# A change to a kernel

A Trainium2 kernel in raw Bass for eight cores. Each change is traced through the code before it is run; then its result is given, and at the end why.

## The inputs

From the reference program:

~~~python
kernel_name = 'mk_seq_postln_d1_jaxref_1024_e2a92d'
~~~

The reference program's inputs, by name, type and shape, before any split over the cores:

~~~text
L0_attn_x: float32 [1, 16384, 1024]
L0_attn_time_mix_k: float32 [1, 1, 1024]
L0_attn_time_mix_v: float32 [1, 1, 1024]
L0_attn_time_mix_r: float32 [1, 1, 1024]
L0_attn_time_decay: float32 [16, 64]
L0_attn_time_first: float32 [16, 64]
L0_attn_Wk: float32 [1024, 1024]
L0_attn_Wv: float32 [1024, 1024]
L0_attn_Wr: float32 [1024, 1024]
L0_attn_Wo: float32 [1024, 1024]
L0_attn_ln_g: float32 [1024]
L0_attn_ln_b: float32 [1024]
L0_ffn_gate_w: float32 [8, 1024]
L0_ffn_w_up: float32 [8, 2048, 1024]
L0_ffn_w_down: float32 [8, 1024, 2048]
L0_ffn_expert_bias: float32 [8]
~~~

## The kernel

This version passes the check below. Parts that the changes do not touch are left out, as marked.

~~~python
import contextlib
import numpy as np
import concourse.bass as bass
import concourse.mybir as mybir
from concourse.bass_utils import run_bass_kernel_spmd
F32 = mybir.dt.float32
BF16 = mybir.dt.bfloat16
I32 = mybir.dt.int32
U8 = mybir.dt.uint8
AF = mybir.ActivationFunctionType
ALU = mybir.AluOpType
AX = mybir.AxisListType
NCORES = 8
C = 1024
KC = 8
TC = 2048
WARM = 512
TT = 512
NT = 1 + TC // TT
# ... lines 20 to 46 left out
class Signal:
    def __init__(self, sem, known):
        self.sem = sem
# ... lines 50 to 52 left out
    def up(self, *event, step=1):
        self.n += step
        self.found[event] = self.n
        return self.sem, step
    def at(self, *event):
        return self.known[event] if self.known is not None else 1
def view(t, first, *dims, partitions=128):
# ... lines 60 to 70 stand in the diff
def build_once(known):
    nc = bass.Bass("TRN2", target_bir_lowering=False)
    xt_d = nc.dram_tensor("xt", [NT, 128, KC * (TT + 1)], F32, kind="ExternalInput").ap()
    xr_d = nc.dram_tensor("xr", [TC, C], F32, kind="ExternalInput").ap()
    wk_d = nc.dram_tensor("wk", [128, KC * C], F32, kind="ExternalInput").ap()
# ... lines 76 to 82 left out
    x1_d = nc.dram_tensor("x1", [TC, C], BF16, kind="Internal").ap()
    y_d = nc.dram_tensor("y", [NBLK * 128, C], BF16, kind="Internal").ap()
    st = contextlib.ExitStack()
    with st:
        def sb(name, shape, dt):
            return st.enter_context(nc.sbuf_tensor(name, shape, dt))
        W8 = sb("W8", [128, NSLOT * QE * 2], U8)
        XTN = KC * (TT + 1)
# ... lines 91 to 95 left out
        SMALL = sb("SMALL", [128, 96], F32)
# ... lines 97 to 111 left out
        RT = sb("RT", [128, 320], F32)
        EX = sb("EX", [128, 112], F32)
# ... lines 114 to 125 left out
        SL = 2 * QE
# ... lines 127 to 133 left out
        ZX = W8[:, 5 * SL:6 * SL].bitcast(F32).rearrange("p (j c) -> p j c", j=4)
        X1B = W8[:, 6 * SL:6 * SL + 8192].bitcast(BF16).rearrange("p (n c) -> p n c", n=4)
        GT = W8[:, 6 * SL + 8192:6 * SL + 12288].bitcast(F32).rearrange("p (k t) -> p k t", k=KC)
# ... lines 137 to 157 left out
        U = [st.enter_context(nc.psum_tensor(f"U{i}", [128, 1024], F32)) for i in range(4)]
        P = [U[i // 2][:, (i % 2) * 512:(i % 2) * 512 + 512] for i in range(8)]
        PB = [p.bitcast(BF16) for p in P]
        sg = {s: Signal(st.enter_context(nc.semaphore(s)), known and known[s]) for s in SIGNALS}
        sem = {s: st.enter_context(nc.semaphore(s)) for s in LOADS}
# ... lines 163 to 166 left out
        xrsem = [sem["d_xr0"], sem["d_xr1"], sem["d_xr2"], sem["d_xr3"]]
        def up(name, *event):
            return sg[name].up(*event)
        def at(name, *event):
            return sg[name].sem, sg[name].at(*event)
        def down_bank(n, half, b):
            return 5 + (4 * n + 2 * half + b) % 3
        V, S, T_, G, SY = nc.vector, nc.scalar, nc.tensor, nc.gpsimd, nc.sync
        blk = st.enter_context(nc.Block())
        LAST = NT - 1
        @blk.tensor
        def _(eng):
            def project(bank, w, x, mc):
                for kc in range(KC):
                    ins = T_.matmul(P[bank], w[:, kc, mc * 128:(mc + 1) * 128], x[:, kc, :],
                                    start=(kc == 0), stop=(kc == KC - 1))
                return ins
            def gate_round(t, m, bank):
                j, half = divmod(m, 2)
                eng.wait_ge(*at("a_x1", t, j))
                for i in range(4):
                    k = half * 4 + i
                    ins = T_.transpose(P[bank][:, i * 128:(i + 1) * 128],
# ... lines 190 to 196 stand in the diff
                for k in range(KC):
                    ins = T_.matmul(P[7][:, j * 8:(j + 1) * 8], GT[:, k, :],
                                    c("gate", k * 8, k * 8 + 8),
                                    start=(k == 0), stop=(k == KC - 1))
                ins.then_inc(*up("p_logit", t, j))
            def rank(t):
                eng.wait_ge(*at("v_pre", t))
                eng.wait_ge(*at("a_score", t))
                T_.matmul(P[7][:, 64:96], TRI, BOTH[:, :], start=True, stop=False)
                T_.matmul(P[7][:, 64:96], ONEB, PRE[:, :], start=False, stop=True
                          ).then_inc(*up("p_rank", t))
            def tokens(t):
                eng.wait_ge(*at("v_hot", t, "s"))
                for i in range(8):
                    ins = T_.matmul(P[1][:, 0:256], HIGH[:, i * 128:(i + 1) * 128], LOW[:, i, :],
                                    start=(i == 0), stop=(i == 7))
                ins.then_inc(*up("p_tok", t))
            def fold(mc):
                if mc == 0:
                    eng.wait_ge(sem["d_wo"], 16)
                    eng.wait_ge(*at("v_gb"))
                if mc < 4:
                    for kc in (2 * mc, 2 * mc + 1):
                        for n in range(2):
                            ins = T_.matmul(P[6 + n], GB[:, kc, :], WOS[:, kc, n * 512:(n + 1) * 512],
# ... lines 222 to 224 left out
                elif mc in (5, 6):
                    eng.wait_ge(*at("a_setup", "sums" if mc == 5 else "mean"))
                    for n in range(2):
                        ins = T_.matmul(P[6 + n], PICKG if mc == 5 else PICKB, SUMS[:, n * 512:(n + 1) * 512],
                                        start=True, stop=True)
                    ins.then_inc(*up("p_setup", "g" if mc == 5 else "b"))
            def attention(t):
                b = t % 2
                for mc in range(KC):
                    if mc == 0:
                        eng.wait_ge(sem["d_wk"], 16)
# ... lines 236 to 238 left out
                    if mc >= 2:
                        eng.wait_ge(*at("a_k", t, mc - 2))
                    elif t > 0:
                        eng.wait_ge(*at("a_k", t - 1, KC - 2 + mc))
# ... lines 243 to 245 left out
                    if mc == 0:
                        eng.wait_ge(sem["d_wv"], 16)
# ... lines 248 to 255 left out
                    if t > 0:
                        if mc == 0:
                            eng.wait_ge(sem["d_wr"], 16)
                            eng.wait_ge(*at("v_mixr", t, KC - 1))
                        if mc >= 2:
                            eng.wait_ge(*at("v_o", t, mc - 2))
                        if t > 1 and mc == 0:
                            eng.wait_ge(*at("v_z", t - 1, 3))
# ... lines 264 to 277 stand in the diff
                if t == 1:
                    eng.wait_ge(sem["d_cstb"], 16)
                for j in range(4):
                    for i, src in enumerate((O, OSQ)):
                        for kc in range(KC):
                            ins = T_.matmul(P[0][:, 2 * j + i:2 * j + i + 1],
# ... lines 284 to 286 left out
            def out_proj(t):
                if t == 1:
                    eng.wait_ge(*at("v_wo", KC - 1))
                for j in range(4):
                    if j >= 2:
                        eng.wait_ge(*at("v_z", t, j - 2))
                    for n in range(2):
                        for kc in range(KC):
                            ins = T_.matmul(P[2 + 2 * (j % 2) + n], O[:, kc, j * 128:(j + 1) * 128],
                                            WOT[:, kc, n * 512:(n + 1) * 512],
                                            start=(kc == 0), stop=(kc == KC - 1))
                    ins.then_inc(*up("p_wo", t, j))
# ... lines 299 to 307 stand in the diff
            rank(LAST - 1)
# ... lines 309 to 315 stand in the diff
                    eng.wait_ge(*at("v_st", LAST, "mean"))
                gate_round(LAST, m, bank)
                if m in (3, 5, 7):
                    logits(LAST, m // 2 - 1)
            logits(LAST, 3)
            tokens(LAST - 1)
            rank(LAST)
            T_.matmul(P[6][:, 0:8], ONEB, CUM[:, :], start=True, stop=True
                      ).then_inc(*up("p_count", 0))
            eng.wait_ge(*at("v_tok", LAST - 1))
            tokens(LAST)
            eng.wait_ge(*at("v_tab", "hot"))
            eng.wait_ge(*at("v_tab", "tok"))
            T_.matmul(P[0][:, 64:64 + NBLK], TOK[:, :], ONEHOT[:, :], start=True, stop=True
                      ).then_inc(*up("p_count", 2))
            T_.matmul(P[6][:, 16:16 + NBLK], c("erow"), ONEHOT[:, :], start=True, stop=True
# ... lines 332 to 344 left out
            def up_half(n, half):
# ... lines 346 to 348 left out
                for j in range(4 * half, 4 * half + 4):
# ... lines 350 to 353 left out
                    for hb in (2 * j, 2 * j + 1):
                        for k in range(KC):
                            ins = T_.matmul(P[j % 4][:, 256 * (hb % 2):256 * (hb % 2) + 256],
# ... lines 357 to 359 left out
            def down_half(n, half):
                w = weights(n, 2 + half).rearrange("p (k m) -> p k m", k=HC)
                for b in range(2):
                    if 4 * n + 2 * half + b >= 3:
                        eng.wait_ge(*at("v_yb", 4 * n + 2 * half + b - 3))
                    for k in range(HC):
                        ins = T_.matmul(P[down_bank(n, half, b)], HT[n % 2][:, k, b * 128:(b + 1) * 128],
# ... lines 367 to 383 left out
        def _(eng):
            def mix(t, kc, name, dst, tm):
# ... lines 386 to 389 left out
                V.scalar_tensor_tensor(dst[t % 2][:, kc, :], D[kc % 2], c(tm, kc, kc + 1),
                                       XT[:, kc, 0:TT], ALU.mult, ALU.add
                                       ).then_inc(*up(name, t, kc))
            def mixes(t, kc, which):
                if "k" in which:
                    mix(t, kc, "v_mixk", MK, "tmk")
                if "v" in which:
                    mix(t, kc, "v_mixv", MV, "tmv")
                if "r" in which and t > 0:
                    mix(t, kc, "v_mixr", MR, "tmr")
# ... lines 400 to 409 stand in the diff
                    eng.wait_ge(*at("v_state", t - 1, mc))
# ... lines 411 to 417 stand in the diff
                              ).then_inc(*up("v_state", t, mc))
# ... lines 419 to 425 stand in the diff
                        eng.wait_ge(*at("p_wo", t - 1, 3))
                    eng.wait_ge(*at("v_wkv", t, mc))
# ... lines 428 to 433 stand in the diff
                for kc in range(KC):
                    V.scalar_tensor_tensor(WOT[:, kc, :], WOS[:, kc, :], c("g", kc, kc + 1), MEANW,
                                           ALU.mult, ALU.subtract).then_inc(*up("v_wo", kc))
            MEAN, MSQ, VAR, STD, RSTD0 = [SMALL[:, 4 * i:4 * i + 4] for i in range(5)]
            def norm0(t):
                eng.wait_ge(*at("p_stat", t))
                V.tensor_scalar(MEAN, view(U[0], 0, [2, 4]), 1.0 / C, None, ALU.mult
                                ).then_inc(*up("v_st", t, "m"))
                V.tensor_scalar(VAR, view(U[0], 1, [2, 4]), 1.0 / C, LN_EPS, ALU.mult, ALU.add
# ... lines 443 to 447 left out
                eng.wait_ge(*at("a_root", t, "o"))
                V.reciprocal(RSTD0, STD).then_inc(*up("v_st", t, "r"))
                eng.wait_ge(*at("v_st", t, "r"))
            def zed(t, j):
                eng.wait_ge(*at("p_wo", t, j))
                eng.wait_ge(*at("g_x", t, j))
                V.scalar_tensor_tensor(ZX[:, j, :], U[1 + j % 2][:, :], RSTD0[:, j:j + 1], ZX[:, j, :],
                                       ALU.mult, ALU.add, accum_out=SMALL[:, 32 + j:33 + j]
                                       ).then_inc(*up("v_z", t, j))
            def norm1(t, j):
                s_, ss, mean, var, std, rstd, nmr, sq = [SMALL[:, 32 + 4 * i + j:33 + 4 * i + j]
# ... lines 459 to 461 left out
                eng.wait_ge(*at("a_sq", t, j))
                eng.wait_ge(*at("v_ln", t, j, "m"))
                V.tensor_tensor(sq, mean, mean, ALU.mult).then_inc(*up("v_ln", t, j, "sq"))
                V.tensor_scalar(var, ss, 1.0 / C, LN_EPS, ALU.mult, ALU.add
# ... lines 466 to 468 left out
            def norm1b(t, j):
                s_, ss, mean, var, std, rstd, nmr, sq = [SMALL[:, 32 + 4 * i + j:33 + 4 * i + j]
                                                         for i in range(8)]
                eng.wait_ge(*at("a_root", t, j))
# ... lines 473 to 476 left out
            SC = RT[:, 0:32]
            BI, EQ, PR, B2, DD, TM, TN = [RT[:, 32 * i:32 * i + 32] for i in range(1, 8)]
            M1, F1 = RT[:, 256:260], RT[:, 260:264]
            def by_e(a):
                return a.rearrange("p (j e) -> p j e", j=4)
            def spread(a, first, n=NE, j=4):
                return view(a, first, [1, j], [0, n])
            def top(t, src, dst, n):
                V.tensor_reduce(M1, by_e(src), AX.X, ALU.max).then_inc(*up("v_mask", t, n, "max"))
                eng.wait_ge(*at("v_mask", t, n, "max"))
                V.tensor_tensor(by_e(EQ), by_e(src), spread(RT, 256), ALU.is_equal
# ... lines 488 to 491 left out
                V.tensor_reduce(F1, by_e(PR), AX.X, ALU.max).then_inc(*up("v_mask", t, n, "first"))
                eng.wait_ge(*at("v_mask", t, n, "first"))
                V.tensor_tensor(by_e(dst), by_e(PR), spread(RT, 260), ALU.is_equal
                                ).then_inc(*up("v_mask", t, n, "one"))
                eng.wait_ge(*at("v_mask", t, n, "one"))
            def masks(t):
                q = (t - 1) * 32
                eng.wait_ge(*at("a_score", t))
                V.tensor_tensor(BI, SC, c("eb"), ALU.add).then_inc(*up("v_mask", t, "b"))
                eng.wait_ge(*at("v_mask", t, "b"))
                top(t, BI, MASK1[:, q:q + 32], 1)
                V.scalar_tensor_tensor(B2, MASK1[:, q:q + 32], NEG, BI, ALU.mult, ALU.add
                                       ).then_inc(*up("v_mask", t, "b2"))
                eng.wait_ge(*at("v_mask", t, "b2"))
                top(t, B2, MASK2[:, q:q + 32], 2)
                if t > 1:
                    eng.wait_ge(*at("p_rank", t - 1))
                V.tensor_tensor(BOTH[:, :], MASK1[:, q:q + 32], MASK2[:, q:q + 32], ALU.add
                                ).then_inc(*up("v_mask", t, "both"))
                V.tensor_copy(PRE[:, 0:8], CUM[:, :]).then_inc(*up("v_mask", t, "p0"))
                eng.wait_ge(*at("v_mask", t, "p0"))
                for j in range(1, 5):
                    dst = PRE[:, 8 * j:8 * j + 8] if j < 4 else CUM[:, :]
                    ins = V.tensor_tensor(dst, PRE[:, 8 * j - 8:8 * j], BOTH[:, 8 * j - 8:8 * j],
                                          ALU.add)
                    if j < 4:
                        ins.then_inc(*up("v_mask", t, "p", j))
# ... lines 519 to 535 stand in the diff
                    eng.wait_ge(*at("v_dst", t, "m", i))
                    V.tensor_reduce(d[:, 4 * t - 4:4 * t], by_e(tmp), AX.X, ALU.add
                                    ).then_inc(*up("v_dst", t, "s", i))
                for i, d in enumerate((D1, D2)):
                    eng.wait_ge(*at("v_dst", t, "s", i))
                    V.tensor_copy(LOI[:, 4 * i:4 * i + 4], d[:, 4 * t - 4:4 * t]
                                  ).then_inc(*up("v_dst", t, "i", i))
                eng.wait_ge(*at("v_dst", t, "i", 1))
                V.tensor_scalar(LOI[:, 8:16], LOI[:, 0:8], 127, None, ALU.bitwise_and
                                ).then_inc(*up("v_dst", t, "and"))
                eng.wait_ge(*at("v_dst", t, "and"))
                V.tensor_copy(HILO[:, 0:8], LOI[:, 8:16]).then_inc(*up("v_dst", t, "lo"))
                eng.wait_ge(*at("v_dst", t, "lo"))
                for i, d in enumerate((D1, D2)):
                    V.tensor_tensor(HILO[:, 8 + 4 * i:12 + 4 * i], d[:, 4 * t - 4:4 * t],
                                    HILO[:, 4 * i:4 * i + 4], ALU.subtract).then_inc(*up("v_dst", t, "hi", i))
                iota = view(CONST, CST["iota"][0], [0, 8], [1, 128])
                if t > 1:
                    eng.wait_ge(*at("p_tok", t - 1))
                V.tensor_tensor(LOW[:, :, 128:256], iota, view(HILO, 0, [1, 8], [0, 128]), ALU.is_equal
                                ).then_inc(*up("v_hot", t, "lo"))
                eng.wait_ge(*at("v_dst", t, "hi", 1))
                V.scalar_tensor_tensor(view(HIGH, 0, [128, 8], [1, 128]), iota, 128.0,
                                       view(HILO, 8, [1, 8], [0, 128]), ALU.mult, ALU.is_equal
                                       ).then_inc(*up("v_hot", t, "hi"))
                eng.wait_ge(*at("v_hot", t, "lo"))
                V.tensor_scalar(LOW[:, :, 0:128], LOW[:, :, 128:256], c("p"), None, ALU.mult
                                ).then_inc(*up("v_hot", t, "p"))
                eng.wait_ge(*at("v_hot", t, "p"))
                for i in range(2):
                    V.tensor_tensor(LOW[:, 4 * i:4 * i + 4, 128:256], LOW[:, 4 * i:4 * i + 4, 128:256],
                                    view(CONST, CST["sub"][0] + 4 * t - 4, [1, 4], [0, 128]), ALU.mult
                                    ).then_inc(*up("v_hot", t, "s") if i else up("v_hot", t, "s0"))
            def add_tokens(t):
                eng.wait_ge(*at("p_tok", t))
                if t == 1:
                    V.tensor_copy(TOKS[:, :], P[1][:, 0:256]).then_inc(*up("v_tok", t))
                else:
                    eng.wait_ge(*at("v_tok", t - 1))
                    V.tensor_tensor(TOKS[:, :], TOKS[:, :], P[1][:, 0:256], ALU.add
                                    ).then_inc(*up("v_tok", t))
            V.memset(ONES, 1.0).then_inc(*up("v_set", 0))
            V.memset(CUM[:, :], 0.0).then_inc(*up("v_set", 1))
            V.memset(EX[:, 16:17], float(NPAIR)).then_inc(*up("v_set", 2))
            eng.wait_ge(*at("v_set", 1))
            eng.wait_ge(sem["d_cst"], 16)
            for kc in range(KC):
                V.tensor_scalar(GB[:, kc, 0:64], ONES[:, 0:64], c("g", kc, kc + 1), None, ALU.mult
                                ).then_inc(*up("v_set", "g", kc))
                V.tensor_scalar(GB[:, kc, 64:128], ONES[:, 0:64], c("b", kc, kc + 1), None, ALU.mult
                                ).then_inc(*up("v_set", "b", kc))
            V.tensor_scalar(PICKG, ONES, c("ident", 0, 1), 1.0 / C, ALU.mult, ALU.mult
                            ).then_inc(*up("v_set", "pickg"))
            V.tensor_scalar(PICKB, ONES, c("ident", 64, 65), None, ALU.mult).then_inc(*up("v_gb"))
            for kc in range(KC):
                mixes(0, kc, "kv")
            eng.wait_ge(*at("a_dec"))
            for mc in range(KC):
                chain(0, mc)
            for t in range(1, NT):
                for mc in range(KC):
# ... lines 597 to 606 stand in the diff
                zed(t, 0)
                zed(t, 1)
                norm1(t, 0)
                zed(t, 2)
                norm1b(t, 0)
                norm1(t, 1)
                zed(t, 3)
# ... lines 614 to 625 stand in the diff
            places(LAST)
# ... lines 627 to 633 stand in the diff
            eng.wait_ge(*at("v_tab", "over"))
            V.tensor_reduce(ex(PAIRS), K8, AX.X, ALU.add).then_inc(*up("v_tab", "pairs"))
            eng.wait_ge(*at("v_tab", "pairs"))
            V.tensor_tensor(K9, view(EX, PAIRS, [0, 8], [1, 9]),
                            view(CONST, CST["lt"][0], [9, 8], [1, 9]), ALU.mult
                            ).then_inc(*up("v_tab", "lt"))
# ... lines 640 to 650 stand in the diff
            V.scalar_tensor_tensor(LEFT, ex(SEL, 1), -2.0, c("j"), ALU.mult, ALU.add
                                   ).then_inc(*up("v_tab", "left"))
            V.scalar_tensor_tensor(AT, ex(SEL + 1, 1), 2.0, c("j1"), ALU.mult, ALU.add
                                   ).then_inc(*up("v_tab", "at"))
            eng.wait_ge(*at("v_tab", "at"))
            V.scalar_tensor_tensor(PLACE, LEFT, 0.0, AT, ALU.is_lt, ALU.mult).then_inc(*up("v_tab", "place"))
            eng.wait_ge(*at("v_tab", "place"))
            V.tensor_scalar(ONEHOT[:, :], c("iota1"), PLACE, None, ALU.is_equal
                            ).then_inc(*up("v_tab", "hot"))
            add_tokens(LAST)
# ... lines 661 to 666 stand in the diff
            def pairs(first, a, b):
                return GROUP[:, first + a:first + b]
            FROM, SKIP, N = 0, NPAIR, NPAIR - 1
            V.tensor_copy(pairs(FROM, 0, NPAIR), view(U[3], 16, [2, NPAIR])).then_inc(*up("v_tab", "from"))
            eng.wait_ge(*at("v_tab", "from"))
            V.tensor_scalar(pairs(SKIP, 1, N), pairs(FROM, 1, N), 0.0, None, ALU.is_equal
                            ).then_inc(*up("v_tab", "empty"))
            V.tensor_tensor(RT[:, 1:SPLIT], pairs(FROM, 1, SPLIT), pairs(FROM, 0, SPLIT - 1), ALU.is_equal
                            ).then_inc(*up("v_tab", "again0"))
            V.tensor_tensor(RT[:, SPLIT:N], pairs(FROM, SPLIT, N), pairs(FROM, SPLIT + 1, NPAIR), ALU.is_equal
                            ).then_inc(*up("v_tab", "again1"))
            eng.wait_ge(*at("v_tab", "again1"))
            V.tensor_tensor(pairs(SKIP, 1, N), pairs(SKIP, 1, N), RT[:, 1:N], ALU.add).then_inc(*up("v_tab", "skip"))
            eng.wait_ge(*at("v_tab", "skip"))
            V.scalar_tensor_tensor(pairs(FROM, 1, N), pairs(SKIP, 1, N), 65536.0, pairs(FROM, 1, N),
                                   ALU.mult, ALU.add).then_inc(*up("v_tab", "row"))
            eng.wait_ge(*at("v_tab", "row"))
            V.tensor_tensor(WIDX[:, 16:16 * N].rearrange("p (n k) -> p n k", k=16),
                            view(GROUP, 1, [1, N - 1], [0, 16]),
                            view(CONST, CST["wrow"][0], [0, N - 1], [1, 16]), ALU.add
                            ).then_inc(*up("v_tab", "widx"))
            P8 = view(RT, 0, [8, NSUB], [1, 8])
            def tables():
                V.scalar_tensor_tensor(ex(BASE), ex(BEFORE), 256.0, c("e2k"), ALU.mult, ALU.subtract
                                       ).then_inc(*up("v_fin", "base"))
                eng.wait_ge(*at("v_fin", "base"))
            def positions(a, m, d, pi):
                V.tensor_tensor(P8, view(m, 0, [8, NSUB], [1, 8]), view(EX, BASE, [0, NSUB], [1, 8]), ALU.mult
                                ).then_inc(*up("v_fin", a, "x"))
                eng.wait_ge(*at("v_fin", a, "x"))
                V.tensor_reduce(RT[:, 128:128 + NSUB], P8, AX.X, ALU.add).then_inc(*up("v_fin", a, "base"))
                eng.wait_ge(*at("v_fin", a, "base"))
                V.tensor_tensor(pi[:, :], RT[:, 128:128 + NSUB], d[:, :], ALU.add
# ... lines 700 to 708 left out
            def rows_out(n, half, b):
# ... lines 710 to 713 left out
                V.tensor_copy(YB[blk % NYB][:, 512 * half:512 * half + 512], P[down_bank(n, half, b)]
# ... lines 715 to 733 left out
            eng.wait_ge(sem["d_x1in"], 32)
            def col(k, i):
                return LASTS[:, k * NSUB + i:k * NSUB + i + 1]
            def sum_a(i):
                eng.wait_ge(tsem[i], 32)
                V.scalar_tensor_tensor(OUT[:, i, :], YA[:, 2 * i, :], WW1[:, i:i + 1], X1L[i],
                                       ALU.mult, ALU.add).then_inc(*up("v_z1", i))
            def sum_b(i):
                eng.wait_ge(*at("v_z1", i))
                V.scalar_tensor_tensor(OUT[:, i, :], YA[:, 2 * i + 1, :], WW2[:, i:i + 1], OUT[:, i, :],
                                       ALU.mult, ALU.add, accum_out=col(0, i)
                                       ).then_inc(*up("v_z2", i))
            def moments(i):
                eng.wait_ge(*at("v_z2", i))
                V.tensor_scalar(col(2, i), col(0, i), 1.0 / C, None, ALU.mult
                                ).then_inc(*up("v_nm", i, "m"))
                eng.wait_ge(*at("v_nm", i, "m"))
                V.tensor_tensor(col(3, i), col(2, i), col(2, i), ALU.mult
                                ).then_inc(*up("v_nm", i, "sq"))
                eng.wait_ge(*at("a_ss", i))
                V.tensor_scalar(col(1, i), col(1, i), 1.0 / C, LN_EPS, ALU.mult, ALU.add
                                ).then_inc(*up("v_nm", i, "e"))
                eng.wait_ge(*at("v_nm", i, "e"))
                V.tensor_tensor(col(1, i), col(1, i), col(3, i), ALU.subtract
                                ).then_inc(*up("v_nm", i, "v"))
            def scales(i):
                eng.wait_ge(*at("a_sd", i))
                V.reciprocal(col(5, i), col(4, i)).then_inc(*up("v_nm", i, "r"))
                eng.wait_ge(*at("v_nm", i, "r"))
                V.scalar_tensor_tensor(col(3, i), col(2, i), -1.0, col(5, i), ALU.mult, ALU.mult
                                       ).then_inc(*up("v_nm", i, "n"))
# ... lines 765 to 774 left out
        def _(eng):
            STD = SMALL[:, 12:16]
            VAR = SMALL[:, 8:12]
            def k_copy(t, mc):
# ... lines 779 to 783 left out
                S.activation(KB[mc % 2], P[mc % 2], AF.Copy).then_inc(*up("a_k", t, mc))
            def o_square(t, mc):
# ... lines 786 to 788 left out
                S.activation(OSQ[:, mc, :], O[:, mc, :], AF.Square).then_inc(*up("a_osq", t, mc))
            def gate_copy(t, m, bank):
                half = m % 2
                eng.wait_ge(*at("p_round", t, m))
                if m >= 2:
                    eng.wait_ge(*at("p_logit", t, m // 2 - 1))
                elif t > 1:
                    eng.wait_ge(*at("p_logit", t - 1, 3))
                S.activation(GT[:, 4 * half:4 * half + 4, :].rearrange("p k t -> p (k t)"), P[bank],
                             AF.Copy).then_inc(*up("a_gt", t, m))
            def score(t):
                eng.wait_ge(*at("p_logit", t, 3))
                if t > 1:
                    eng.wait_ge(*at("v_mask", t - 1, "ww", 1))
                S.activation(RT[:, 0:32], U[3][:, 512:544], AF.Sigmoid).then_inc(*up("a_score", t))
            def small(k, j):
# ... lines 805 to 812 stand in the diff
                S.activation(small(4, j), small(3, j), AF.Sqrt).then_inc(*up("a_root", t, j))
# ... lines 814 to 821 stand in the diff
            S.activation(DEC[:, :], c("td"), AF.Exp).then_inc(*up("a_dec"))
            for mc in range(KC):
                k_copy(0, mc)
# ... lines 825 to 832 stand in the diff
                    if t == 1 and mc == 5:
                        eng.wait_ge(*at("p_setup", "g"))
                        S.activation(MEANW, U[3][:, :], AF.Copy).then_inc(*up("a_setup", "mean"))
# ... lines 836 to 848 stand in the diff
                square(t, 0)
                square(t, 1)
# ... lines 851 to 863 stand in the diff
                if j >= NRE:
                    eng.wait_ge(*at("v_h", n, j - NRE))
                elif n > 0:
                    eng.wait_ge(*at("v_h", n - 1, HC // 2 - NRE + j))
                S.activation(RE[j % NRE], P[j % 4], AF.Relu).then_inc(*up("a_relu", n, j))
            def rows_t(n, b):
# ... lines 870 to 873 left out
                S.activation(XTT[n % 2][:, :, b * 128:(b + 1) * 128],
# ... lines 875 to 886 left out
            for i in range(NSUB + 1):
                if i < NSUB:
                    eng.wait_ge(*at("v_z2", i))
                    S.activation(JUNK[:, 1024 * (i % 2):1024 * (i % 2) + 1024], OUT[:, i, :], AF.Square,
                                 accum_out=col(1, i)).then_inc(*up("a_ss", i))
                    eng.wait_ge(*at("v_nm", i, "v"))
                    S.activation(col(4, i), col(1, i), AF.Sqrt).then_inc(*up("a_sd", i))
                if i > 0:
                    eng.wait_ge(*at("v_nm", i - 1, "n"))
                    S.activation(OUT[:, i - 1, :], OUT[:, i - 1, :], AF.Identity, bias=col(3, i - 1),
                                 scale=col(5, i - 1)).then_inc(*up("a_out", i - 1))
        @blk.gpsimd
        def _(eng):
            def delta(t, kc):
                if kc == 0:
                    eng.wait_ge(sem["d_x"], 16 * (t + 1))
# ... lines 903 to 908 left out
                G.tensor_tensor(D[kc % 2], XT[:, kc, 1:TT + 1], XT[:, kc, 0:TT], ALU.subtract
                                ).then_inc(*up("g_d", t, kc))
            def residual(t, j):
                eng.wait_ge(xrsem[j], 16 * t)
# ... lines 913 to 918 stand in the diff
                            wx_d[row:row + 512, :].rearrange("(k p) c -> p k c", p=128)
                            ).then_inc(wsem[q], 16)
            def load(n, quarter):
                q = 4 * (n % 2) + quarter
                eng.wait_ge(*at(*(("p_up", n - 2, 3), ("p_up", n - 2, 7), ("p_dn", n - 2, 1, 0),
                       ("p_dn", n - 2, 1, 1))[quarter]))
                for k in range(4):
                    col = 16 * ORDER[n] + 4 * quarter + k
                    G.indirect_dma_start(SLOT[q][:, k * 2048:(k + 1) * 2048], None, wx_d,
# ... lines 928 to 930 left out
            def gather(n):
                for b in range(2):
# ... lines 933 to 936 left out
                    G.indirect_dma_start(XG[:, blk % RING, :], None, x1_d,
                                         bass.IndirectOffsetOnAxis(IDX[:, col:col + 1], 0)
                                         ).then_inc(gsem[blk % RING], 16)
            LAST_ROW = G.to_reg(NE * 16 * 128 - 1)
            G.dma_start(CONSTB[:, :], cstb_d).then_inc(sem["d_cstb"], 16)
            G.dma_start(WKT, wk_d.rearrange("p (k m) -> p k m", k=KC)).then_inc(sem["d_wk"], 16)
            G.dma_start(WVT, wv_d.rearrange("p (k m) -> p k m", k=KC)).then_inc(sem["d_wv"], 16)
            for kc in range(KC):
                delta(0, kc)
            G.dma_start(WRT, wr_d.rearrange("p (k m) -> p k m", k=KC)).then_inc(sem["d_wr"], 16)
            for kc in range(KC):
                delta(1, kc)
            for t in range(1, NT):
                for kc in range(KC):
                    if t + 1 < NT:
# ... lines 952 to 962 stand in the diff
            for n in range(2):
                gather(n)
            eng.wait_ge(*at("p_round", LAST, 7))
            preload(1, 1)
            eng.wait_ge(*at("p_tok", LAST))
            preload(1, 2)
            eng.wait_ge(*at("v_o", LAST, KC - 1))
# ... lines 970 to 985 left out
            G.dma_start(F8[:, 0:24576].bitcast(BF16).rearrange("p (n c) -> p n c", n=12),
                        x1_d[0:1536, :].rearrange("(n p) c -> p n c", p=128)).then_inc(sem["d_x1in"], 16)
            eng.wait_ge(*at("p_dn", NLIST - 2, 1, 1))
            G.dma_start(F8[:, 32768:40960].bitcast(BF16).rearrange("p (n c) -> p n c", n=4),
                        x1_d[1536:2048, :].rearrange("(n p) c -> p n c", p=128)).then_inc(sem["d_x1in"], 16)
# ... lines 991 to 994 left out
            for i in range(NSUB):
                for k, pi in enumerate((PI1, PI2)):
                    G.indirect_dma_start(YA[:, 2 * i + k, :], None, y_d,
# ... lines 998 to 1002 left out
        def _(eng):
            def x_load(t):
                SY.dma_start(XT, xt_d[t].rearrange("p (k t) -> p k t", k=KC)).then_inc(sem["d_x"], 16)
            SY.dma_start(CONST[:, :], cst_d).then_inc(sem["d_cst"], 16)
# ... lines 1007 to 1010 left out
            SY.dma_start(WOS, wo_d.rearrange("p (k m) -> p k m", k=KC)).then_inc(sem["d_wo"], 16)
# ... lines 1012 to 1014 left out
            x_load(2)
            for t in range(1, NT):
                for j in range(4):
                    if t == 1:
# ... lines 1019 to 1034 stand in the diff
                    eng.wait_ge(*at("v_yb", 4 * n + 2 + b))
                    SY.dma_start(y_d[place * 128:(place + 1) * 128, :], YB[blk % NYB]
                                 ).then_inc(ysem[blk % NYB], 16)
            for i in range(NSUB):
                eng.wait_ge(*at("a_out", i))
                SY.dma_start(out_d[i * 128:(i + 1) * 128, :], OUT[:, i, :]).then_inc(sem["d_out"], 16)
            eng.wait_ge(sem["d_out"], 16 * NSUB)
# ... lines 1042 to 1054 left out
def kernel(L0_attn_x, L0_attn_time_mix_k, L0_attn_time_mix_v, L0_attn_time_mix_r,
# ... lines 1056 to 1106 left out
    up = np.asarray(L0_ffn_w_up, np.float32).transpose(0, 2, 1)
# ... lines 1108 to 1118 left out
    for core in range(NCORES):
# ... lines 1120 to 1125 left out
        m["xt"] = np.stack([chunks(np.ascontiguousarray(xs[t * TT:t * TT + TT + 1].T))
# ... lines 1127 to 1133 left out
~~~

## The check

Each version is built for the chip and then run in the instruction-level simulator with its race detector on. The run must end, and the outputs must be finite and agree with the reference within bounds. A version can fail by a data race, a semaphore race, a deadlock, NaN or inf, wrong values, a read of memory that it has not written, or a refusal by the build. The simulator fills memory that was never written with NaN and refuses most reads of bytes that still belong to an earlier tile. The race detector takes semaphore waits and drains, with what follows from them, as order. Queue order serves between TensorE's matmuls and transposes, except in the row-tile case below; on another engine it does not order a compute instruction's write after an earlier compute instruction's read, whatever the distance. It also counts as data races, when nothing orders them, two engines on one PSUM bank and 32-partition quadrant, reads included; two matmuls from different row tiles of one tiling mode into one bank and quadrant; and two Pool instructions in which different Q7 cores both read or both write the same 16 partitions, the cores being counted from each operand's start partition. A wait on an engine's compute instruction covers its earlier compute instructions. Most reads of SBUF or PSUM bytes last written under another tensor's name are refused, padding included.

## Change 1, to the kernel above

~~~diff
--- before.py
+++ after.py
@@ -60,11 +60,11 @@
     return bass.AP(t, first, [[t.shape[1], partitions], *[list(d) for d in dims]])
 SIGNALS = ("p_k", "p_v", "p_r", "p_stat", "p_wo", "p_round", "p_logit", "p_rank", "p_setup", "p_count", "p_tok",
            "p_up", "p_dn", "p_xt",
-           "a_dec", "a_k", "a_osq", "a_cvec", "a_setup", "a_sq", "a_root", "a_x1b", "a_x1", "a_gt", "a_score",
+           "a_dec", "a_k", "a_osq", "a_cvec", "a_setup", "a_sq", "a_root", "a_x1", "a_gt", "a_score",
            "a_relu", "a_xt", "a_ss", "a_sd", "a_out",
            "v_tm", "v_mixk", "v_mixv", "v_mixr", "v_kv", "v_scan", "v_state", "v_wkv", "v_o",
            "v_gb", "v_wo", "v_st", "v_z", "v_ln", "v_mask", "v_pre", "v_dst", "v_hot", "v_tok", "v_tab", "v_fin", "v_h", "v_yb",
-           "v_z1", "v_z2", "v_nm", "v_set",
+           "v_z1", "v_z2", "v_gt", "v_nm", "v_set",
            "g_d", "g_x")
 LOADS = ("d_cst", "d_cstb", "d_wk", "d_wv", "d_wr", "d_wo", "d_x", "d_x1",
          "d_xr0", "d_xr1", "d_xr2", "d_xr3", "d_x1in", "d_out", "d_y")
@@ -190,7 +190,8 @@
                                        ZX[:, j, k * 128:(k + 1) * 128], IDF)
                 ins.then_inc(*up("p_round", t, m))
             def logits(t, j):
-                eng.wait_ge(*at("a_gt", t, 2 * j + 1))
+                eng.wait_ge(*at("a_gt", t, 2 * j))
+                eng.wait_ge(*at("v_gt" if t == LAST else "a_gt", t, 2 * j + 1))
                 if t > 1 and j == 0:
                     eng.wait_ge(*at("a_score", t - 1))
                     eng.wait_ge(*at("v_dst", t - 1, "d"))
@@ -264,14 +265,17 @@
                         project(4 + mc % 2, WRT, MR[b], mc).then_inc(*up("p_r", t, mc))
                     if t == 1:
                         fold(mc)
-                    if t > 1:
-                        if mc > 0:
-                            eng.wait_ge(*at("a_gt", t - 1, mc - 1))
-                        if mc in (2, 4, 6):
+                    if t > 1 and mc > 0:
+                        if mc > 1:
+                            eng.wait_ge(*at("a_gt", t - 1, mc - 2))
+                        if mc in (3, 5, 7):
                             logits(t - 1, mc // 2 - 1)
-                        gate_round(t - 1, mc, 6)
-                    if t > 2 and mc == 1:
+                        gate_round(t - 1, mc - 1, 6)
+                    if t > 2 and mc == 2:
                         rank(t - 2)
+                if t > 1:
+                    eng.wait_ge(*at("a_gt", t - 1, 6))
+                    gate_round(t - 1, 7, 6)
             def stats(t):
                 eng.wait_ge(*at("v_o", t, KC - 1))
                 eng.wait_ge(*at("a_osq", t, KC - 1))
@@ -299,9 +303,11 @@
             attention(0)
             for t in range(1, NT):
                 attention(t)
-                if t > 1:
+                if t == LAST:
                     logits(t - 1, 3)
                 stats(t)
+                if 1 < t < LAST:
+                    logits(t - 1, 3)
                 if t > 2:
                     tokens(t - 2)
                 out_proj(t)
@@ -309,7 +315,7 @@
             for m in range(8):
                 bank = (0, 2, 6)[m % 3]
                 if m >= 3:
-                    eng.wait_ge(*at("a_gt", LAST, m - 3))
+                    eng.wait_ge(*at("v_gt" if m % 2 == 0 else "a_gt", LAST, m - 3))
                 elif bank == 2:
                     eng.wait_ge(*at("v_z", LAST, 2))
                 elif bank == 0:
@@ -400,10 +406,11 @@
             def chain(t, mc):
                 i = mc % 2
                 nxt = t + 1 < NT
+                late = nxt and t > 0 and mc == KC - 1
                 eng.wait_ge(*at("p_v", t, mc))
                 eng.wait_ge(*at("a_k", t, mc))
                 V.tensor_tensor(KV[i], P[2 + i], KB[i], ALU.mult).then_inc(*up("v_kv", t, mc))
-                if nxt:
+                if nxt and not late:
                     mixes(t + 1, mc, "k")
                 eng.wait_ge(*at("v_kv", t, mc))
                 if t > 0:
@@ -411,7 +418,7 @@
                 V.tensor_tensor_scan(A[i], view(DEC, mc, [0, TT]), KV[i],
                                      STATE[:, mc:mc + 1] if t > 0 else 0.0, ALU.mult, ALU.add
                                      ).then_inc(*up("v_scan", t, mc))
-                if nxt:
+                if nxt and not late:
                     mixes(t + 1, mc, "v")
                 eng.wait_ge(*at("v_scan", t, mc))
                 V.tensor_copy(STATE[:, mc:mc + 1], A[i][:, TT - 1:TT]
@@ -419,7 +426,7 @@
                 if t > 0:
                     V.scalar_tensor_tensor(KV[i], KV[i], c("tf", mc, mc + 1), A[i], ALU.mult, ALU.add
                                            ).then_inc(*up("v_wkv", t, mc))
-                if nxt:
+                if nxt and not late:
                     mixes(t + 1, mc, "r")
                 if t > 0:
                     if t > 1 and mc == 0:
@@ -428,6 +435,8 @@
                     eng.wait_ge(*at("p_r", t, mc))
                     V.tensor_tensor(O[:, mc, :], P[4 + i], KV[i], ALU.mult
                                     ).then_inc(*up("v_o", t, mc))
+                if late:
+                    mixes(t + 1, mc, "kvr")
             def fold():
                 eng.wait_ge(*at("a_setup", "mean"))
                 eng.wait_ge(*at("p_setup", "b"))
@@ -519,17 +528,29 @@
                         eng.wait_ge(*at("v_mask", t, "p", j))
                     else:
                         ins.then_inc(*up("v_pre", t))
+                if t < LAST:
+                    weights_of(t)
+            def weights_of(t):
+                q = (t - 1) * 32
                 for i, (m, ww) in enumerate(((MASK1, WW1), (MASK2, WW2))):
                     V.tensor_tensor(TM, m[:, q:q + 32], SC, ALU.mult).then_inc(*up("v_mask", t, "w", i))
                     eng.wait_ge(*at("v_mask", t, "w", i))
                     V.tensor_reduce(ww[:, 4 * t - 4:4 * t], by_e(TM), AX.X, ALU.add
                                     ).then_inc(*up("v_mask", t, "ww", i))
                     eng.wait_ge(*at("v_mask", t, "ww", i))
-            def places(t):
-                q = (t - 1) * 32
+            def gate_half(m):
+                eng.wait_ge(*at("p_round", LAST, m))
+                eng.wait_ge(*at("p_logit", LAST if m > 1 else LAST - 1, m // 2 - 1 if m > 1 else 3))
+                V.tensor_copy(GT[:, 4:8, :].rearrange("p k t -> p (k t)"), P[(0, 2, 6)[m % 3]]
+                              ).then_inc(*up("v_gt", LAST, m))
+            def ranks(t):
                 eng.wait_ge(*at("p_rank", t))
                 V.tensor_tensor(DD, U[3][:, 512 + 64:512 + 96], c("ebase"), ALU.add
                                 ).then_inc(*up("v_dst", t, "d"))
+            def places(t):
+                q = (t - 1) * 32
+                if t != LAST - 1:
+                    ranks(t)
                 eng.wait_ge(*at("v_dst", t, "d"))
                 for i, (m, d, tmp) in enumerate(((MASK1, D1, TM), (MASK2, D2, TN))):
                     V.tensor_tensor(tmp, m[:, q:q + 32], DD, ALU.mult).then_inc(*up("v_dst", t, "m", i))
@@ -597,10 +618,10 @@
                     chain(t, mc)
                     if t == 1 and mc == 6:
                         fold()
-                    if mc == 1 and t > 2:
+                    if mc == 2 and t > 2:
                         places(t - 2)
                 norm0(t)
-                if t > 1:
+                if t == LAST:
                     masks(t - 1)
                 if t > 2:
                     add_tokens(t - 2)
@@ -614,12 +635,20 @@
                 norm1b(t, 1)
                 norm1(t, 2)
                 norm1b(t, 2)
+                if t == LAST:
+                    ranks(LAST - 1)
+                    gate_half(1)
                 norm1(t, 3)
                 norm1b(t, 3)
+                if t == LAST:
+                    gate_half(3)
+                if 1 < t < LAST:
+                    masks(t - 1)
             places(LAST - 1)
+            for m in (5, 7):
+                gate_half(m)
             masks(LAST)
             add_tokens(LAST - 1)
-            eng.wait_ge(*at("v_pre", LAST))
             ROWS, PAIRS, BEFORE, BASE, SEL = 0, 8, 17, 25, 33
             def ex(first, n=8):
                 return EX[:, first:first + n]
@@ -627,7 +656,7 @@
             eng.wait_ge(*at("p_count", 0))
             V.tensor_copy(ex(ROWS), P[6][:, 0:8]).then_inc(*up("v_tab", "n"))
             eng.wait_ge(*at("v_tab", "n"))
-            K8, K9 = view(RT, 0, [8, 8], [1, 8]), view(RT, 0, [9, 8], [1, 9])
+            K8, K9 = view(RT, 32, [8, 8], [1, 8]), view(RT, 32, [9, 8], [1, 9])
             V.tensor_tensor(K8, view(EX, ROWS, [1, 8], [0, 8]),
                             view(CONST, CST["k256"][0], [8, 8], [1, 8]), ALU.is_gt
                             ).then_inc(*up("v_tab", "over"))
@@ -640,11 +669,11 @@
             eng.wait_ge(*at("v_tab", "lt"))
             V.tensor_reduce(ex(BEFORE), K9, AX.X, ALU.add).then_inc(*up("v_tab", "before"))
             eng.wait_ge(*at("v_tab", "before"))
-            V.tensor_tensor(view(RT, 80, [8, 2], [1, 8]), view(EX, PAIRS, [9, 2], [1, 8]),
+            V.tensor_tensor(view(RT, 104, [8, 2], [1, 8]), view(EX, PAIRS, [9, 2], [1, 8]),
                             view(CONST, CST["eq"][0], [0, 2], [1, 8]), ALU.mult
                             ).then_inc(*up("v_tab", "mine"))
             eng.wait_ge(*at("v_tab", "mine"))
-            V.tensor_reduce(ex(SEL, 2), view(RT, 80, [8, 2], [1, 8]), AX.X, ALU.add
+            V.tensor_reduce(ex(SEL, 2), view(RT, 104, [8, 2], [1, 8]), AX.X, ALU.add
                             ).then_inc(*up("v_tab", "sel"))
             AT, LEFT, PLACE = [ex(SEL + 2 + i, 1) for i in range(3)]
             eng.wait_ge(*at("v_tab", "sel"))
@@ -661,6 +690,7 @@
             eng.wait_ge(*at("v_tok", LAST))
             V.scalar_tensor_tensor(TOK[:, :], TOKS[:, 128:256], 128.0, TOKS[:, 0:128], ALU.mult, ALU.add
                                    ).then_inc(*up("v_tab", "tok"))
+            weights_of(LAST)
             eng.wait_ge(*at("p_count", 2))
             V.tensor_copy(IDX[:, :], P[0][:, 64:64 + NBLK]).then_inc(*up("v_tab", "idx"))
             eng.wait_ge(*at("p_count", 1))
@@ -805,8 +835,6 @@
                 return SMALL[:, 32 + 4 * k + j:33 + 4 * k + j]
             def square(t, j):
                 eng.wait_ge(*at("v_z", t, j))
-                if t > 1:
-                    eng.wait_ge(sem["d_x1"], 16 * 4 * (t - 1))
                 S.activation(X1B[:, j, :], ZX[:, j, :], AF.Square, accum_out=small(1, j)
                              ).then_inc(*up("a_sq", t, j))
                 eng.wait_ge(*at("v_ln", t, j, "v"))
@@ -814,8 +842,6 @@
             def normal(t, j):
                 eng.wait_ge(*at("v_ln", t, j, "n"))
                 eng.wait_ge(*at("a_sq", t, j))
-                S.activation(X1B[:, j, :], ZX[:, j, :], AF.Identity, bias=small(6, j), scale=small(5, j)
-                             ).then_inc(*up("a_x1b", t, j))
                 S.activation(ZX[:, j, :], ZX[:, j, :], AF.Identity, bias=small(6, j), scale=small(5, j)
                              ).then_inc(*up("a_x1", t, j))
             eng.wait_ge(sem["d_cst"], 16)
@@ -825,8 +851,8 @@
             for t in range(1, NT):
                 for mc in range(KC):
                     k_copy(t, mc)
-                    if t > 1 and mc > 0:
-                        gate_copy(t - 1, mc - 1, 6)
+                    if t > 1 and mc > 1:
+                        gate_copy(t - 1, mc - 2, 6)
                     if t == 1 and mc == 4:
                         eng.wait_ge(*at("p_setup", "sums"))
                         S.activation(SUMS, U[3][:, :], AF.Copy).then_inc(*up("a_setup", "sums"))
@@ -836,13 +862,17 @@
                     if mc > 0:
                         o_square(t, mc - 1)
                 if t > 1:
+                    gate_copy(t - 1, 6, 6)
+                if t == LAST:
                     gate_copy(t - 1, 7, 6)
                 o_square(t, KC - 1)
+                if 1 < t < LAST:
+                    gate_copy(t - 1, 7, 6)
                 if t == 1:
                     eng.wait_ge(*at("p_setup", "b"))
                     eng.wait_ge(*at("v_wo", KC - 1))
                     S.activation(CV, U[3][:, :], AF.Copy).then_inc(*up("a_cvec"))
-                if t > 1:
+                if t == LAST:
                     score(t - 1)
                 eng.wait_ge(*at("v_st", t, "var"))
                 S.activation(STD, VAR, AF.Sqrt).then_inc(*up("a_root", t, "o"))
@@ -851,13 +881,19 @@
                 normal(t, 0)
                 square(t, 2)
                 normal(t, 1)
+                if t == LAST:
+                    gate_copy(LAST, 0, 0)
                 square(t, 3)
                 normal(t, 2)
+                if t == LAST:
+                    gate_copy(LAST, 2, 6)
                 normal(t, 3)
-            for m in range(8):
-                gate_copy(LAST, m, (0, 2, 6)[m % 3])
-                if m == 4:
-                    S.activation(SMALL[:, 80:81], SMALL[:, 32:33], AF.Sigmoid)
+                if 1 < t < LAST:
+                    score(t - 1)
+                if t == LAST:
+                    gate_copy(LAST, 4, 2)
+            gate_copy(LAST, 6, 0)
+            S.activation(SMALL[:, 80:81], SMALL[:, 32:33], AF.Sigmoid)
             score(LAST)
             def relu(n, j):
                 eng.wait_ge(*at("p_up", n, j))
@@ -913,6 +949,10 @@
                 if t == 1 and j == 0:
                     eng.wait_ge(*at("a_cvec"))
                 G.tensor_tensor(ZX[:, j, :], ZX[:, j, :], CV, ALU.add).then_inc(*up("g_x", t, j))
+            def keep(t, j):
+                eng.wait_ge(*at("a_x1", t, j))
+                r = (t - 1) * TT + j * 128
+                G.dma_start(x1_d[r:r + 128, :], ZX[:, j, :]).then_inc(sem["d_x1"], 16)
             def preload(which, quarter):
                 q, row = 4 * which + quarter, 2048 * (7 * which) + 512 * quarter
                 G.dma_start(SLOT[q].rearrange("p (k c) -> p k c", k=4),
@@ -952,11 +992,17 @@
                         delta(t + 1, kc)
                 for j in range(4):
                     residual(t, j)
+                if t < LAST:
+                    for j in range(4):
+                        keep(t, j)
             eng.wait_ge(*at("p_r", LAST, KC - 1))
             for quarter in range(3):
                 preload(0, quarter)
+            for j in range(3):
+                keep(LAST, j)
             eng.wait_ge(*at("p_wo", LAST, 3))
             preload(0, 3)
+            keep(LAST, 3)
             preload(1, 0)
             eng.wait_ge(*at("v_tab", "idx"))
             eng.wait_ge(sem["d_x1"], 16 * 16)
@@ -1019,16 +1065,12 @@
                         eng.wait_ge(*at("v_wo", KC - 1))
                     else:
                         eng.wait_ge(*at("p_round", t - 1, 2 * j + 1))
+                        eng.wait_ge(sem["d_x1"], 16 * 4 * (t - 1))
                     r = (t - 1) * TT + j * 128
                     SY.dma_start(ZX[:, j, :], xr_d[r:r + 128, :]).then_inc(xrsem[j], 16)
                 if t + 2 < NT:
                     eng.wait_ge(*at("v_mixr", t + 1, KC - 1))
                     x_load(t + 2)
-                for j in range(4):
-                    eng.wait_ge(*at("a_x1b", t, j))
-                    r = (t - 1) * TT + j * 128
-                    SY.dma_start(x1_d[r:r + 128, :], X1B[:, j, :]
-                                 ).then_inc(sem["d_x1"], 16)
             for n in range(NLIST):
                 for b in range(2):
                     blk, place = FIRST[n] + b, 2 * ORDER[n] + b
~~~

### Trace

1. Hunks in order.
- Signals: `a_x1b` goes, `v_gt` comes; the count is unchanged.
- `logits`: waits on both GT halves, the odd one from `v_gt` when t is LAST.
- `attention`: gate rounds move one mc later (bank 6), round 7 goes after the loop, rank moves to mc 2.
- Main PE loop: `logits(t-1, 3)` after `stats` except at LAST; the final rounds wait `v_gt` or `a_gt`.
- `chain`: mixes of mc 7 go behind `v_o`.
- `masks` splits into `weights_of`; `ranks` leaves `places`; `gate_half` copies the odd halves on VectorE.
- Tail: `v_pre` wait dropped; K8/K9 move to RT 32, the products to RT 104.
- ScalarE: no bf16 x1 copy, no `d_x1` wait, gate copies and scores reordered.
- Pool: `keep` DMAs ZX (F32) to `x1_d` (BF16).
- SP: ZX reload waits `d_x1`; the old stores go.

2. Is `keep` legal? `G.dma_start(x1_d[r:r + 128, :], ZX[:, j, :])` casts F32 to BF16. The Trainium skill's DMA page ties casting to SWDGE, and this is the GpSimd queue. Shapes are both [128, 1024]. It waits `a_x1(t, j)`, the in-place writer of ZX. The source is SBUF. Legal, with the bytes written first.

3. Can ZX be overwritten while `keep` reads it? For t=2 SP waits `p_round(1, 2j+1)` and `d_x1 >= 64`; four `keep(1, j)` give 4·16 = 64. For t=4 it waits 192, which is twelve keeps. Each wait needs the full total so far, as the DMA page demands.
Could `keep(t, 0)` raise `d_x1` before SP executes its j=3 wait? Pool runs `residual(t, 0..3)` first, and each waits `xrsem[j], 16 * t`, which needs all four ZX loads, issued behind those waits. No later increment can meet an earlier wait. At the end, 16 keeps make 256, equal to `16 * 16` before the gathers. `preload(1, 1)`, which fills slot 5 (ZX), stands after that wait and after `p_round(LAST, 7)`.

4. Does the Pool queue now deadlock? Loop 1 ends in `keep(1, 3)`, needing `a_x1(1, 3)`. Its residuals and `delta(2, *)` are already issued. Loop 2 issues `delta(3, *)` after that, for `mixes(3, *)` in `chain(2, *)`, which nothing in t=1 needs. In loop 3 the same holds with delta 4. At LAST, keeps 0 to 2 follow the residuals, and keep 3 follows `p_wo(LAST, 3)`, which needs only `v_z`. The deltas' own waits are left out, but the order of the `v_mix` events in kc is unchanged. No cycle.

5. X1B still takes `square`'s junk output. Its DMA reader is gone, so the removed `d_x1` wait guards nothing. Next t's square waits `v_z(t+1, j)`; VectorE had waited `a_sq(t, j)` before, so the write after write is ordered as well. No printed line still waits on `a_x1b`.

6. Late mixes: `chain(t, 7)` for t=1,2,3 issues k, v, r after `v_o`. PE needs `v_mixk(t+1, ...)` only in attention(t+1); `x_load(t+2)` waits `v_mixr(t+1, 7)`, still the last of the three. `v_o(t, 7)` needs `p_r(t, 7)`, which needs no mix of t+1 at mc 7. KV and A reuse stays behind intermediate waits such as `v_scan`. Holds.

7. Rounds for t=2: mc=1 makes round 0 on bank 6 after `a_x1(1, 0)`, which ScalarE issues after its reads of U[3]. mc=2 waits `a_gt(1, 0)`; mc=3 waits `a_gt(1, 1)`, does logits 0, then round 2; mc=7 waits `a_gt(1, 5)`, logits 2, round 6; then `a_gt(1, 6)`, round 7.
ScalarE copies m at mc=m+2: m=2 at mc 4 needs `p_logit(1, 0)` from PE mc 3; m=4 at mc 6 needs logits 1 from mc 5; m=6 after the loop needs logits 2 from mc 7. The preceding `k_copy` at each mc needs, of that mc's work on PE, only the early projection. At t=2 and 3 copy 7 follows `o_square(7)`, and PE does round 7, `stats`, then logits 3. At LAST copy 7 precedes `o_square(7)`, and logits 3 waits for it before `stats`. No cycle.

8. Bank 7: for t=3, `rank(1)` at mc 2 waits `v_pre(1)` and `a_score(1)`, both placed at the end of t=2. VectorE reaches `places(1)` after chain(3, 2), whose `p_r(3, 2)` precedes rank. Logits 0 at mc 3 waits `v_dst(1, "d")`, so the DD read is over before the bank is rewritten. `start=True` in rank falls between finished logit groups, so cleared bits cost nothing.

9. Final rounds. Banks for m=0..7: 0,2,6,0,2,6,0,2. ScalarE's copies 0,2,4,6 name banks 0,6,2,0; VectorE's 1,3,5,7 give 2,0,6,2. PE at m=3 waits `a_gt 0`, m=4 `v_gt 1`, m=5 `a_gt 2`, m=6 `v_gt 3`, m=7 `a_gt 4`. All match the copier of m-3, so no two engines share a bank. GT halves: each copy waits the logits that read the previous contents: m=0,1 wait `p_logit(3, 3)`, m=3 logits 0, m=7 logits 2. `p_count` on bank 6 follows logits 3, behind `v_gt 7`.

10. Does this tail cycle? VectorE: norm1b(2), ranks(3), gate_half(1), norm1(3). `ranks(3)` needs `p_rank(3)`, after out_proj(4), `v_pre(3)` and `a_score(3)`, all earlier. gate_half(1) needs round 1, thus `a_x1(4, 0)` and `v_z(4, 2)`: done earlier. ScalarE: normal 1, copy 0, square 3, normal 2, copy 2, normal 3, copy 4. Square 3's VAR wait is met by norm1(3), after gate_half(1). Copy 2 needs logits 0, which needs copy 0, `v_gt 1` and `v_dst(3, "d")`. Copy 4 needs logits 1, hence round 5, copy 2 and gate_half(3); that last waits only for round 3 and logits 0, and stands behind norm1b(3), which needs square 3. gate_half(5) needs logits 1; logits 2 needs copy 4 and `v_gt 5`; logits 3 needs copy 6 and `v_gt 7`. Every link points backwards.

11. RT: `weights_of(LAST)` needs SC (0:32) alive. K8 spans 32:96, K9 32:104, products 104:120; SC is spared. BI, EQ and PR there have waited readers. TM (192:224) and DD (160:192) are apart. SC's later overwrite, `RT[:, 1:SPLIT]`, comes after the waits on `"ww"`. `score(LAST)` waits `v_mask(3, "ww", 1)`, issued in `masks(3)`. `places(3)` alone skips `ranks`, already called once.

12. Dropped `v_pre(LAST)` wait: `ranks(LAST)` waits `p_rank(LAST)`, and PE's rank waits `v_pre(LAST)`. Order is kept. `masks(t-1)` moved later still waits `p_rank(t-2)` before rewriting BOTH and PRE. Removing the VectorE accumulations' old position does not expose bank 0 or 1: `out_proj` j≥2 waits `v_z`, issued after `add_tokens`.

13. Weighing: no fault found. The riskiest new access is the `keep` read of ZX against the next reload; `eng.wait_ge(sem["d_x1"], 16 * 4 * (t - 1))` closes it, and residual's `xrsem` wait shields that count. The two-engine GT hand-over is next, closed by the parity of the `v_gt`/`a_gt` waits. Unseen lines leave a modest doubt. The forecast is a pass.

Verdict before the run: it passes the check (chance of passing: 84 in 100).

### Result

The version passed the check. It also gave the right result on a Trainium2 chip.

## Why change 1 passed

A near version deadlocked:

~~~text
DeadlockException: Deadlock detected!
simulate(): machine quiescent with 5 timeline(s) still parked — deadlock:
  Core 0: PE waits for DVE, DVE waits for PE.
  Core 0: PE is stuck at I-1955 (EventSemaphore, just before kernel.py:199): v_dst (Sem145) is 22 and must be >= 23. DVE I-8520 (TensorTensor, kernel.py:549) would add 1, but comes 3 instructions after I-8517, where DVE is stuck; 21 more instructions would add to it.
  Core 0: DVE is stuck at I-8517 (EventSemaphore, just before kernel.py:544): p_logit (Sem106) is 12 and must be >= 13. PE I-1963 (Matmult, kernel.py:199) would add 1, but comes 8 instructions after I-1955, where PE is stuck; 3 more instructions would add to it.
[cut]
~~~

From that version to this one:

~~~diff
--- before.py
+++ after.py
@@ -544,9 +544,12 @@
                 V.tensor_copy(GT[:, 4:8, :].rearrange("p k t -> p (k t)"), P[(0, 2, 6)[m % 3]]
                               ).then_inc(*up("v_gt", LAST, m))
-            def places(t):
-                q = (t - 1) * 32
+            def ranks(t):
                 eng.wait_ge(*at("p_rank", t))
                 V.tensor_tensor(DD, U[3][:, 512 + 64:512 + 96], c("ebase"), ALU.add
                                 ).then_inc(*up("v_dst", t, "d"))
+            def places(t):
+                q = (t - 1) * 32
+                if t != LAST - 1:
+                    ranks(t)
                 eng.wait_ge(*at("v_dst", t, "d"))
                 for i, (m, d, tmp) in enumerate(((MASK1, D1, TM), (MASK2, D2, TN))):
@@ -634,4 +637,5 @@
                 norm1b(t, 2)
                 if t == LAST:
+                    ranks(LAST - 1)
                     gate_half(1)
                 norm1(t, 3)
~~~

The change could most easily have broken in the order of VectorE's work around the last tile's logits. PE's `logits(LAST, 0)` waits `v_dst(3, "d")`, the read of the old ranks in bank 7. `gate_half(3)` on VectorE waits `p_logit(LAST, 0)`, because it rewrites the GT half that those logits read. So the rank copy must stand before `gate_half(3)`. `ranks(LAST - 1)` ahead of `gate_half(1)` does this, and `if t != LAST - 1` keeps `places` from doing it again.

The near version had the addition inside `places`, after `gate_half(3)`. Its message fits: `p_logit` stuck at 12 is three tiles times four, so 13 is `logits(LAST, 0)`. `v_dst` stuck at 22 is two tiles times eleven events, so 23 is `v_dst(3, "d")`. DVE I-8520, the TensorTensor that would supply it, comes 3 instructions after the stuck I-8517. PE I-1963 comes 8 after the stuck I-1955.

The early `ranks(3)` needs only what is already on its way: `p_rank(3)` follows `out_proj(LAST)`, `v_pre(3)` and `a_score(3)`, none of which waits for a later VectorE line. The deciding rule, that a wait holds later work on its engine, shows in the message and the code's order.

The trace in hindsight. Step 10 decided it: it follows `ranks(3)`, `gate_half(1)`, logits 0 and `gate_half(3)` and finds no cycle. Step 13 ranks the ZX reload first, though the near version broke at the hand-over ranked second.

Step 4 is false in "which needs only `v_z`": on PE, `p_wo(LAST, 3)` also stands behind `logits(3, 3)`, the waits of `stats` on `v_o` and `a_osq`, and `tokens(2)`. No cycle follows.

Step 12 is false in "Removing the VectorE accumulations' old position": `add_tokens` in the tile loop was not moved.

Steps 4 and 6 rest partly on left-out lines of `delta` and `mix`. The run settles the cast in `keep` and the missing cycle.

To carry over. When copies that wait for a matmul group move onto another engine, check that everything that group waits for from the same engine is issued before the copy, as `ranks(LAST - 1)` must precede `gate_half(3)`.
